# Spread of the last group's routed expert sum over ScalarE, GpSimd and VectorE, with earlier final probability transposes and a reordered FFN step in the closing frames

A Trainium2 kernel in raw Bass, reviewed for correctness before it was run.

## The reference

~~~python
import numpy as np
import jax
import jax.numpy as jnp
def _softmax(x, axis=-1):
    return jax.nn.softmax(x, axis=axis)
def _gelu(x):
    return jax.nn.gelu(x, approximate=True)
def _silu(x):
    return jax.nn.silu(x)
def _sigmoid(x):
    return jax.nn.sigmoid(x)
def _layernorm(x, axis=-1, eps=1e-05):
    m = jnp.mean(x, axis=axis, keepdims=True)
    v = jnp.var(x, axis=axis, keepdims=True)
    return (x - m) / jnp.sqrt(v + eps)
def _scatter_add(tgt, idx, src, axis=0):
    return tgt.at[idx].add(src)
def _segment_sum(src, seg, n):
    return jax.ops.segment_sum(src, seg, n)
kernel_name = 'mk_xattn_ffn_d1_seqx_r8_025cda'
def setup_inputs(seed: int=0):
    np.random.seed(seed)
    _w = jnp.asarray
    def _rec_inputs():
        import jax
        import jax.numpy as jnp
        _rk = jax.random.key(seed)
        x = 0.002226 + 0.9996 * jax.random.normal(jax.random.fold_in(_rk, 1), (128, 64, 128), jnp.float32)
        _lenS = 64 - jax.random.randint(jax.random.fold_in(_rk, 7), (128,), 0, max(1, 64 // 4) + 1, jnp.int32)
        _lenS2 = 64 - jax.random.randint(jax.random.fold_in(_rk, 8), (128,), 0, max(1, 64 // 4) + 1, jnp.int32)
        _ctx_1024P = jax.random.normal(jax.random.fold_in(_rk, 11), (128, 16, 128), jnp.float32)
        _ctx_1024c = jax.random.dirichlet(jax.random.fold_in(_rk, 511), 0.3 * jnp.ones((16,), jnp.float32), (128, 64))
        _ctx_1024t = jnp.einsum('bsk,bkd->bsd', _ctx_1024c, _ctx_1024P)
        _ctx_1024t = _ctx_1024t * jax.lax.rsqrt(jnp.mean(jnp.square(_ctx_1024t)) + 1e-12) * 0.953939
        ctx_1024 = -0.000125008 + 0.999885 * (_ctx_1024t + 0.3 * jax.random.normal(jax.random.fold_in(_rk, 611), (128, 64, 128), jnp.float32))
        _validS = jnp.arange(64)[None, :] < _lenS[:, None]
        _validS2 = jnp.arange(64)[None, :] < _lenS2[:, None]
        _causal = jnp.tril(jnp.ones((64, 64), dtype=bool))
        mask_BxS2_ik0 = jnp.where(jnp.broadcast_to(_validS2[:, :], (128, 64)), 0, 1).astype(jnp.int32)
        return (x, ctx_1024, mask_BxS2_ik0)
    x, ctx_1024, mask_BxS2_ik0 = _rec_inputs()
    def _L0_xattn_setup():
        import jax, jax.numpy as jnp
        import numpy as np
        LN_EPS = 1e-05
        def layer_norm(x, w, b):
            mu = jnp.mean(x, axis=-1, keepdims=True)
            var = jnp.mean(jnp.square(x - mu), axis=-1, keepdims=True)
            return (x - mu) * jax.lax.rsqrt(var + LN_EPS) * w + b
        key = jax.random.key(seed)
        ks = jax.random.split(key, 8)
        B, F, Q, D = (8, 512, 64, 128)
        H, DH = (16, 64)
        inner = H * DH
        s = 1.0 / np.sqrt(D)
        return {'features': jax.random.normal(ks[0], (B, F, D), jnp.float32), 'latents': jax.random.normal(ks[1], (B, Q, D), jnp.float32), 'key_attention_mask': jax.random.randint(ks[2], (B, F), 0, 2, jnp.int32), 'ln_m_w': jnp.ones((D,), jnp.float32), 'ln_m_b': jnp.zeros((D,), jnp.float32), 'ln_l_w': jnp.ones((D,), jnp.float32), 'ln_l_b': jnp.zeros((D,), jnp.float32), 'Wq': jax.random.normal(ks[3], (D, inner), jnp.float32) * s, 'Wk': jax.random.normal(ks[4], (D, inner), jnp.float32) * s, 'Wv': jax.random.normal(ks[5], (D, inner), jnp.float32) * s, 'Wo': jax.random.normal(ks[6], (inner, D), jnp.float32) * (1.0 / np.sqrt(inner))}
    _L0_xattn_all = _L0_xattn_setup()
    _L0_xattn_in = {k: v for k, v in _L0_xattn_all.items() if k in ('ln_m_w', 'ln_m_b', 'ln_l_w', 'ln_l_b', 'Wq', 'Wk', 'Wv', 'Wo')}
    del _L0_xattn_all
    def _L0_ffn_setup():
        import jax, jax.numpy as jnp
        import numpy as np
        B, S, D = (1, 256, 128)
        E, K, H = (8, 2, 64)
        HS = 128
        key = jax.random.key(seed)
        ks = jax.random.split(key, 8)
        sc = lambda fan_in: 1.0 / np.sqrt(fan_in)
        return {'x': jax.random.normal(ks[0], (B, S, D), jnp.float32), 'gate_w': jax.random.normal(ks[1], (D, E), jnp.float32) * sc(D), 'w1': jax.random.normal(ks[2], (E, D, H), jnp.float32) * sc(D), 'w3': jax.random.normal(ks[3], (E, D, H), jnp.float32) * sc(D), 'w2': jax.random.normal(ks[4], (E, H, D), jnp.float32) * sc(H), 'ws1': jax.random.normal(ks[5], (D, HS), jnp.float32) * sc(D), 'ws3': jax.random.normal(ks[6], (D, HS), jnp.float32) * sc(D), 'ws2': jax.random.normal(ks[7], (HS, D), jnp.float32) * sc(HS)}
    _L0_ffn_all = _L0_ffn_setup()
    _L0_ffn_in = {k: v for k, v in _L0_ffn_all.items() if k in ('gate_w', 'w1', 'w3', 'w2', 'ws1', 'ws3', 'ws2')}
    del _L0_ffn_all
    return {'x': x, 'ctx_1024': ctx_1024, 'mask_BxS2_ik0': mask_BxS2_ik0, 'L0_xattn_ln_m_w': _L0_xattn_in['ln_m_w'], 'L0_xattn_ln_m_b': _L0_xattn_in['ln_m_b'], 'L0_xattn_ln_l_w': _L0_xattn_in['ln_l_w'], 'L0_xattn_ln_l_b': _L0_xattn_in['ln_l_b'], 'L0_xattn_Wq': _L0_xattn_in['Wq'], 'L0_xattn_Wk': _L0_xattn_in['Wk'], 'L0_xattn_Wv': _L0_xattn_in['Wv'], 'L0_xattn_Wo': _L0_xattn_in['Wo'], 'L0_ffn_gate_w': _L0_ffn_in['gate_w'], 'L0_ffn_w1': _L0_ffn_in['w1'], 'L0_ffn_w3': _L0_ffn_in['w3'], 'L0_ffn_w2': _L0_ffn_in['w2'], 'L0_ffn_ws1': _L0_ffn_in['ws1'], 'L0_ffn_ws3': _L0_ffn_in['ws3'], 'L0_ffn_ws2': _L0_ffn_in['ws2']}
def reference(x, ctx_1024, mask_BxS2_ik0, L0_xattn_ln_m_w, L0_xattn_ln_m_b, L0_xattn_ln_l_w, L0_xattn_ln_l_b, L0_xattn_Wq, L0_xattn_Wk, L0_xattn_Wv, L0_xattn_Wo, L0_ffn_gate_w, L0_ffn_w1, L0_ffn_w3, L0_ffn_w2, L0_ffn_ws1, L0_ffn_ws3, L0_ffn_ws2):
    import jax
    import jax.numpy as jnp
    def _L0_xattn_ref(features, latents, key_attention_mask, ln_m_w, ln_m_b, ln_l_w, ln_l_b, Wq, Wk, Wv, Wo):
        import jax, jax.numpy as jnp
        import numpy as np
        LN_EPS = 1e-05
        def layer_norm(x, w, b):
            mu = jnp.mean(x, axis=-1, keepdims=True)
            var = jnp.mean(jnp.square(x - mu), axis=-1, keepdims=True)
            return (x - mu) * jax.lax.rsqrt(var + LN_EPS) * w + b
        H, DH = (16, 64)
        B, F, D = features.shape
        Q = latents.shape[1]
        scale = DH ** (-0.5)
        x = layer_norm(features, ln_m_w, ln_m_b)
        lat = layer_norm(latents, ln_l_w, ln_l_b)
        q = (lat @ Wq).reshape(B, Q, H, DH).transpose(0, 2, 1, 3)
        kv_in = jnp.concatenate([x, lat], axis=1)
        k = (kv_in @ Wk).reshape(B, F + Q, H, DH).transpose(0, 2, 1, 3)
        v = (kv_in @ Wv).reshape(B, F + Q, H, DH).transpose(0, 2, 1, 3)
        q = q * scale
        sim = jnp.einsum('bhqd,bhfd->bhqf', q, k)
        full_mask = jnp.concatenate([key_attention_mask, jnp.ones((B, Q), key_attention_mask.dtype)], axis=1)
        sim = jnp.where(full_mask[:, None, None, :] == 0, -jnp.inf, sim)
        sim = sim - jax.lax.stop_gradient(jnp.max(sim, axis=-1, keepdims=True))
        alphas = jax.nn.softmax(sim, axis=-1)
        out = jnp.einsum('bhqf,bhfv->bhqv', alphas, v)
        out = out.transpose(0, 2, 1, 3).reshape(B, Q, H * DH)
        return out @ Wo
    def _L0_ffn_ref(x, gate_w, w1, w3, w2, ws1, ws3, ws2):
        import jax, jax.numpy as jnp
        import numpy as np
        B, S, D = (1, 256, 128)
        E, K, H = (8, 2, 64)
        HS = 128
        b, s, d = x.shape
        xt = x.reshape(-1, d)
        T = xt.shape[0]
        scores = jax.nn.sigmoid(xt @ gate_w)
        top_scores, top_idx = jax.lax.top_k(scores, K)
        top_scores = top_scores / jnp.sum(top_scores, axis=-1, keepdims=True)
        dense = jnp.zeros((T, E), xt.dtype).at[jnp.arange(T)[:, None], top_idx].set(top_scores)
        h = jax.nn.silu(jnp.einsum('td,edh->teh', xt, w1)) * jnp.einsum('td,edh->teh', xt, w3)
        y = jnp.einsum('teh,ehd->ted', h, w2)
        routed = jnp.einsum('ted,te->td', y, dense)
        shared = jax.nn.silu(xt @ ws1) * (xt @ ws3) @ ws2
        return (shared + routed).reshape(b, s, d)
    x = x + _L0_xattn_ref(ctx_1024, _layernorm(x, axis=-1), mask_BxS2_ik0, L0_xattn_ln_m_w, L0_xattn_ln_m_b, L0_xattn_ln_l_w, L0_xattn_ln_l_b, L0_xattn_Wq, L0_xattn_Wk, L0_xattn_Wv, L0_xattn_Wo)
    x = x + _L0_ffn_ref(_layernorm(x, axis=-1), L0_ffn_gate_w, L0_ffn_w1, L0_ffn_w3, L0_ffn_w2, L0_ffn_ws1, L0_ffn_ws3, L0_ffn_ws2)
    return x
_drawn_inputs = setup_inputs
def setup_inputs(seed=0):
    import zlib
    import numpy as np
    out = dict(_drawn_inputs(seed))
    spreads = {'L0_xattn_ln_m_w': (1.0, 0.2),
     'L0_xattn_ln_m_b': (0.0, 0.1),
     'L0_xattn_ln_l_w': (1.0, 0.2),
     'L0_xattn_ln_l_b': (0.0, 0.1)}
    factors = {}
    for name, (base, spread) in spreads.items():
        noise = np.random.default_rng([zlib.crc32(name.encode()), seed]).standard_normal(out[name].shape)
        drawn = base * np.exp(spread * noise) if base else spread * noise
        out[name] = jnp.asarray(drawn.astype(out[name].dtype))
    for name, factor in factors.items():
        out[name] = (out[name] * factor).astype(out[name].dtype)
    return out
~~~

## The kernel before

This version passed the check below.

Parts that the change does not touch are left out, as marked.

~~~python
import concourse.bass as bass
from concourse import mybir
from contextlib import ExitStack
def xattn_moe_ffn_kernel(nc, x, ctx, mask, ln_m_w, ln_m_b, ln_l_w, ln_l_b, Wq, Wk, Wv, Wo,
                         gate_w, w1, w3, w2, ws1, ws3, ws2, out):
    fp32 = mybir.dt.float32
    f32r = mybir.dt.float32r
    ALU = mybir.AluOpType
    ACT = mybir.ActivationFunctionType
    AX = mybir.AxisListType
    P = 128
    B, S, D = x.shape
    INNER = Wq.shape[1]
    DH = 64
    H = INNER // DH
    E, _, FH = w1.shape
    EPS = 1e-5
    SCALE = float(DH) ** -0.5
    BIG = 1e30
    GB = 4
    NG = B // GB
    GT = GB * S
    HALVES = 2 * GB
    PAIRS = 4
    NT = E * FH // P
    TT = GT // P
    QUAD = 32
    es = ExitStack()
    with es:
        def sb(name, shape, dt=fp32):
            return es.enter_context(nc.sbuf_tensor(name, shape, dt))
        def sem(name):
            return es.enter_context(nc.semaphore(name))
# ... lines 34 to 66 left out
        probsT_dram = [nc.dram_tensor(f"probsT_dram{n}", [P, PAIRS * P], fp32, kind="Internal").ap() for n in range(3)]
# ... lines 68 to 93 left out
        gates_dram = nc.dram_tensor("gates_dram", [E, GT], fp32, kind="Internal").ap()
# ... lines 95 to 98 left out
        with ExitStack() as setup_only:
            def su(name, shape):
                return setup_only.enter_context(nc.sbuf_tensor(name, shape, fp32))
# ... lines 102 to 110 left out
        banks = [es.enter_context(nc.psum_tensor(f"bank{n}", [P, 512], fp32)) for n in range(8)]
# ... lines 112 to 169 left out
        H_in_psum = sem("H_in_psum")
        tanh_done = sem("tanh_done")
        silu_done = sem("silu_done")
        h_prod_done = sem("h_prod_done")
        h_routed_done = sem("h_routed_done")
        y_in_psum = sem("y_in_psum")
        out_ready = sem("out_ready")
        last_y_in_psum = sem("last_y_in_psum")
        last_sum = sem("last_sum")
        GATE_STEPS = 12
        KV_STEPS = 6
        X2_STEPS = 4
        PROJ_HEADS = (0, 2, 4, 6, 8, 12, 16)
        HT = NT + 1
        LAST = NG + 1
        BY_DMA = HALVES * NG - 3
        END_PROJ_HEADS = (0, 2, 4, 6, 8, 16, 16)
        block = es.enter_context(nc.Block())
        def after(eng, semaphore, count):
# ... lines 189 to 192 left out
                frame(i // 2, i % 2)
        def has(j, c, first, last):
            return not isinstance(j, int) or first <= 2 * j + c <= last
        def bank_heads(q):
            return slice(8 * (q // 2) + q % 2, 8 * (q // 2) + 8, 2)
        def has_half(s):
            return 0 <= s < HALVES * NG
        def turned_by_dma(s):
            return 0 <= s < BY_DMA
        def key_order(s):
            flat = probs[s % 4][:, :, :, :].rearrange("p c r k -> p (c r k)")
            return flat.rearrange("p (r k) -> p r k", r=PAIRS)
        def query_chunk(j, p, k):
            ahead = 1 if k >= 1 else 0
            return ((k + 7) % HALVES, ahead) if has(j, p, -ahead, NG - 1 - ahead) else None
        def query_chunk_before(j, p, k):
            if k == 0:
                return (6, 0) if has(j, p, 0, NG - 1) else None
            return query_chunk(j, p, k - 1)
        def head_columns(cT, hd):
            return cT.rearrange("p b t (h q) -> p b t h q", h=8)[:, :, hd // 8, hd % 8, :]
# ... lines 214 to 224 left out
        def x1_half(i):
            return 5 if i == NG else 7
        def ffn_bank(i, r):
            return S_ps[0] if i == LAST and r in (0, 2) else H_ps
        def last_bank(r, a=0):
            return (C_ps[0], C_ps[1], T_ps, S_ps[1], X_ps)[NT if r == NT else 2 * (r % 2) + a]
        def last_cols(r, t):
            return slice(GT * (r // 2) + D * t, GT * (r // 2) + D * (t + 1))
        def ffn_tile(j, p, k):
            i = 2 * j + p
            if not has(j, p, 2, NG + 1):
# ... lines 236 to 240 left out
        def _(sp):
# ... lines 242 to 281 left out
            def frame(j, p):
                i = 2 * j + p
                for k in range(HALVES):
# ... lines 285 to 300 left out
                    if k == 6 and i == NG:
                        sp.wait_ge(gate_step, GATE_STEPS * (NG - 1))
                        sp.wait_ge(gates_loaded, 32 * (NG - 2))
                        for a in range(P // QUAD):
                            sp.dma_start(gates_dram.rearrange("e (t a q) -> e t a q", t=TT, a=P // QUAD)[:, :, a, :],
                                         g_denseT[QUAD * a:QUAD * a + E, :, :]).then_inc(gates_stored, 16)
                    if k == 7 and has(j, p, 2, NG):
                        sp.wait_ge(gates_stored, 64 * (i - 1))
                        after(sp, h_routed_done, NT * (i - 2))
                        for a in range(2):
                            sp.dma_start(gates[FH * a:FH * (a + 1), :, :],
                                         gates_dram.rearrange("(r a) t -> a r t", a=2)[a, :, :].partition_broadcast(FH)
                                         ).then_inc(gates_loaded, 16)
                if i == NG + 2:
                    store_out(i)
            def store_out(i):
                after(sp, out_ready, i - 2)
                sp.dma_start(out.rearrange("b s d -> (b s) d")[bass.ds(GT * (i - 3), GT), :].rearrange("(t q) d -> q t d", q=P),
                             out_sb[(i - 1) % 2][:, :, :]).then_inc(out_stored[(i - 1) % 2], 16)
            frames(sp, frame)
            for n in range(2):
                sp.wait_ge(out_stored[n], 16 * (NG // 2))
        @block.gpsimd
        def _(pool):
            for n, (ap, value) in enumerate((
# ... lines 326 to 329 left out
                    (mask_add[0][:, :, :], 0.0), (mask_add[1][:, :, :], 0.0))):
                nc.gpsimd.memset(ap, value).then_inc(const_set, 1)
                pool.wait_ge(const_set, n + 1)
            nc.gpsimd.affine_select(out=ident[:, :], in_=ident[:, :], compare_op=ALU.not_equal, fill=1.0,
                                    base=0, pattern=[[-1, P]], channel_multiplier=1).then_inc(consts_ready, 1)
            nc.gpsimd.affine_select(out=before[:, :, :], in_=before[:, :, :], compare_op=ALU.is_gt, fill=0.0,
                                    base=0, pattern=[[1, E], [-1, E]], channel_multiplier=0).then_inc(const_set, 1)
            def keys(j, c, steps):
                g, par = 2 * j + c, c % 2
                step = KV_STEPS * g
                if 1 in steps:
                    pool.wait_ge(kv_mv_done, g + 1)
                    nc.gpsimd.tensor_scalar(kv_ve[:, :], kv_mv[:, :, 1], var_mul[:, 0:1], var_add[:, 0:1],
                                            ALU.mult, ALU.add).then_inc(kv_step, 1)
                    pool.wait_ge(kv_step, step + 1)
                    nc.gpsimd.tensor_tensor(kv_r[:, :], kv_ve[:, :], minus_half[:, :], ALU.pow).then_inc(kv_step, 1)
                if 3 in steps:
                    pool.wait_ge(kv_step, step + 2)
                    nc.gpsimd.tensor_tensor(kv_n[:, :, :], kv_raw[par][:, :, :],
                                            kv_mv[:, :, 0].unsqueeze(2).broadcast_to([P, GB, D]),
                                            ALU.subtract).then_inc(kv_step, 1)
                if 4 in steps:
                    pool.wait_ge(kv_step, step + 3)
                    nc.gpsimd.tensor_tensor(kv_n[:, :, :], kv_n[:, :, :], kv_r[:, :].unsqueeze(2).broadcast_to([P, GB, D]),
                                            ALU.mult).then_inc(kv_step, 1)
                if 5 in steps:
                    pool.wait_ge(kv_step, step + 4)
                    if isinstance(j, int) and g == 0:
                        pool.wait_ge(ln_w_loaded, 64)
                    nc.gpsimd.tensor_tensor(kv_n[:, :, :], kv_n[:, :, :],
                                            ln_w_bc[:, :].unsqueeze(1).broadcast_to([P, GB, D]), ALU.mult).then_inc(kv_step, 1)
                if 6 in steps:
                    pool.wait_ge(kv_step, step + 5)
                    after(pool, C_in_psum, HALVES * (g - 2))
                    nc.gpsimd.tensor_tensor(kv_f[g % 3][:, :, :], kv_n[:, :, :],
                                            ln_b_bc[:, :].unsqueeze(1).broadcast_to([P, GB, D]), ALU.add).then_inc(kv_step, 1)
            def center(i):
                step = X2_STEPS * (i - 1)
                after(pool, x2T_in_psum, i - 1)
                nc.gpsimd.tensor_tensor(x2[:, :, :], x1_of(i)[:, :, :],
                                        x1_mv[:, :, 0].unsqueeze(2).broadcast_to([P, TT, D]),
                                        ALU.subtract).then_inc(x2_step, 1)
                pool.wait_ge(x2_step, step + 3)
                nc.gpsimd.tensor_tensor(x2[:, :, :], x2[:, :, :], x1_r[:, :].unsqueeze(2).broadcast_to([P, TT, D]),
                                        ALU.mult).then_inc(x2_step, 1)
            def frame(j, p):
                i = 2 * j + p
                for k in range(HALVES):
                    e = HALVES * i + k
                    if has_half(e):
                        n = e % 4
                        pool.wait_ge(rdenom_ready, e + 1)
                        by_pair = (probs[n][:, :, :, :].rearrange("p c r k -> p r c k") if e < BY_DMA else
                                   key_order(e).rearrange("p r (c k) -> p r c k", k=QUAD))
                        nc.gpsimd.tensor_tensor(by_pair, by_pair,
                                                rdenom[n][:, :].unsqueeze(2).unsqueeze(3).broadcast_to([P, PAIRS, P // QUAD, QUAD]),
                                                ALU.mult).then_inc(probs_ready, 1)
                    if k in (2, 3) and has(j, p, 3, NG + 1):
                        if k == 2:
                            pool.wait_ge(gates_loaded, 32 * (i - 2))
                            pool.wait_ge(h_prod_done, HT * (i - 2))
                        for r in (0, 1) if k == 2 else (2, 3):
                            nc.gpsimd.tensor_tensor(h[1 - p][:, r, :], h[1 - p][:, r, :], gates[:, r, :],
                                                    ALU.mult).then_inc(h_routed_done, 1)
                    if k == 0 and has(j, p, 2, NG):
                        center(i - 1)
                    if has(j, p, -2, NG - 3):
                        keys(j, p + 2, {3: (1, 2), 4: (3,), 5: (4,), 6: (5,), 7: (6,)}.get(k, ()))
                    if k == x1_half(i) and has(j, p, 1, NG):
                        step = X2_STEPS * (i - 1)
                        pool.wait_ge(x1_step, 3 * i)
                        nc.gpsimd.tensor_scalar(x1_ve[:, :], x1_mv[:, :, 1], 1.0, eps_col[:, 0:1],
                                                ALU.mult, ALU.add).then_inc(x2_step, 1)
                        pool.wait_ge(x2_step, step + 1)
                        nc.gpsimd.tensor_tensor(x1_r[:, :], x1_ve[:, :], minus_half[:, 0:TT],
                                                ALU.pow).then_inc(x2_step, 1)
                        if i == NG:
                            center(i)
            frames(pool, frame)
        @block.scalar
        def _(act):
            nc.scalar.dma_start(wv_raw[:, :], Wv).then_inc(wvo_loaded, 16)
            nc.scalar.dma_start(wo_raw[:, :, :], Wo.rearrange("(c p) n -> p c n", p=P)).then_inc(wvo_loaded, 16)
            for n in (1, 3, 5):
                act.wait_ge(wT_in_psum, n + 1)
                nc.scalar.copy(wT[n // 2][:, 4:8, :], banks[n][:, :].rearrange("p (c d) -> p c d", c=4)
                               ).then_inc(wT_act_ready, 1)
            for q in range(8):
                act.wait_ge(MV_in_psum, q + 1)
                nc.scalar.mul(MV_hi[q // 4][:, bank_heads(q % 4), :], banks[q][:, :].rearrange("p (h d) -> p h d", h=4),
                              -SCALE if q < 4 else 1.0).then_inc(MV_hi_ready, 1)
            def project(i):
                act.wait_ge(W_in_psum, i)
                after(act, attn_in_psum, i - 1)
                nc.scalar.copy(attnT[:, :], W_ps).then_inc(attnT_ready, 1)
            def frame(j, p):
                i = 2 * j + p
                for k in range(HALVES):
# ... lines 428 to 431 left out
                    if tile is not None:
                        n = tile[1]
                        act.wait_ge(H_in_psum, n + 1)
                        after(act, silu_done, n)
                        nc.scalar.activation(h_tanh[:, :], ffn_bank(i, tile[0])[:, 0:GT], ACT.Tanh, scale=0.5).then_inc(tanh_done, 1)
                    chunk = query_chunk_before(j, p, k)
                    if chunk is not None:
                        c, ahead = chunk
                        act.wait_ge(t_in_psum, e + 7)
                        after(act, S_in_psum, HALVES * (i + ahead - 1) + (4 if c < 4 else 8))
                        nc.scalar.copy(tT[:, :, 2 * c:2 * c + 2, :].rearrange("p b h q -> p h b q"),
                                       query_bank(c, e - 1)[:, :].rearrange("p (h b q) -> p h b q", h=2, b=GB)).then_inc(t_ready, 1)
                    if has_half(e - 4):
                        c = e - 4
                        g, kl = c // HALVES, c % HALVES
                        act.wait_ge(C_in_psum, c + 1)
                        if kl == 0:
                            after(act, W_in_psum, g - 1)
                        nc.scalar.copy(by_quad(cT_hi[g % 2][:, kl % 4, kl // 4, :]),
                                       C_ps[c % 2][:, :].rearrange("p (a r q) -> p a r q", r=PAIRS, q=QUAD)).then_inc(cT_hi_ready, 1)
                    if i == NG and k < 3:
                        c = BY_DMA + k
                        act.wait_ge(last_pT_in_psum, k + 1)
                        act.wait_ge(C_in_psum, c - 2)
                        nc.scalar.copy(pT[c % 3][:, :].rearrange("p (a r q) -> p r a q", r=PAIRS, q=QUAD),
                                       S_ps[k % 2][:, :].rearrange("p (r a q) -> p r a q", r=PAIRS, q=QUAD)
                                       ).then_inc(last_pT_ready, 1)
                    if k == 2 and has(j, p, 2, NG + 1):
                        act.wait_ge(gate_in_psum, i - 1)
                        after(act, gate_step, GATE_STEPS * (i - 3) + 1)
                        nc.scalar.activation(g_exp[:, :, :], X_ps[:, 0:TT * E].rearrange("p (t e) -> p t e", e=E),
                                             ACT.Exp, scale=-1.0).then_inc(gate_exp_done, 1)
                    if k == attn_half(i) and has(j, p, 1, NG - 1):
                        project(i)
                    if k == 1 and has(j, p, 2, NG + 1):
                        act.wait_ge(x2T_in_psum, i - 1)
                        after(act, gate_in_psum, i - 2)
                        nc.scalar.copy(x2T[:, :], X_ps[:, 0:GT]).then_inc(x2T_ready, 1)
                        after(act, H_in_psum, HT * (i - 2))
                        nc.scalar.copy(x2T_hi[:, :], X_ps[:, 0:GT]).then_inc(x2T_hi_ready, 1)
                    if k == 0 and has(j, p, -1, NG - 2):
                        act.wait_ge(kvT_in_psum, i + 2)
                        after(act, S_in_psum, HALVES * i)
                        nc.scalar.copy(kvT[1 - p][:, :, :], X_ps[:, :].rearrange("p (b f) -> p b f", b=GB)
# ... lines 476 to 480 left out
                    if has_half(e + 1):
                        c = e + 1
                        for r in range(PAIRS):
                            act.wait_ge(logits_ready, PAIRS * c + r + 1)
                            if r == 0:
                                after(act, probsT_ready, c - 3)
                            nc.scalar.activation(probs[c % 4][:, :, r, :] if c < BY_DMA else
                                                 key_order(c)[:, r, :].rearrange("p (c k) -> p c k", k=QUAD),
                                                 logits[c % 2][:, r, :].rearrange("p (c k) -> p c k", k=QUAD),
                                                 ACT.Exp, bias=neg_max[c % 2][:, r:r + 1], scale=-1.0,
                                                 accum_out=denom[c % 4][:, r:r + 1]).then_inc(exp_done, 1)
                    if k == 6 and has(j, p, 2, NG - 1):
                        act.wait_ge(gate_step, GATE_STEPS * (i - 1))
                        after(act, gates_loaded, 32 * (i - 2))
                        for a in range(P // QUAD):
                            nc.scalar.dma_start(gates_dram.rearrange("e (t a q) -> e t a q", t=TT, a=P // QUAD)[:, :, a, :],
                                                g_denseT[QUAD * a:QUAD * a + E, :, :]).then_inc(gates_stored, 16)
            frames(act, frame)
        @block.vector
        def _(dve):
            def ffn_constants(k):
                n = k % 2
                stage = w13_stage[n][:, :].rearrange("p (t f) -> p t f", f=P)
                if k == 0:
                    dve.wait_ge(ffn_w_loaded, 7 * 16)
                if k in (0, 1):
                    nc.vector.tensor_copy(w13_hi[:, n, :, :], stage).then_inc(dve_consts, 1)
# ... lines 508 to 511 left out
                if k == 4:
                    nc.vector.tensor_scalar(w2_sb[:, :, :], w2_sb[:, :, :], 0.5, None, ALU.mult).then_inc(dve_consts, 1)
            def convert_mask(j, c):
                g, par = 2 * j + c, c % 2
                dve.wait_ge(mask_loaded[par], 16 * (j + c // 2 + 1))
                after(dve, logits_ready, PAIRS * HALVES * (g - 1))
                nc.vector.tensor_scalar(mask_add[par][:, :, 0:S], mask_raw[par][:, :, :], 0.0, BIG,
                                        ALU.is_equal, ALU.mult).then_inc(mask_ready, 1)
            def gate(i, steps):
                step = GATE_STEPS * (i - 1)
                other = g_score[:, :, :].unsqueeze(2).broadcast_to([P, TT, E, E])
                own = g_score[:, :, :].unsqueeze(3).broadcast_to([P, TT, E, E])
                if 1 in steps:
                    dve.wait_ge(gate_exp_done, i)
                    nc.vector.tensor_scalar(g_one[:, :, :], g_exp[:, :, :], 1.0, None, ALU.add).then_inc(gate_step, 1)
                if 2 in steps:
                    dve.wait_ge(gate_step, step + 1)
                    nc.vector.reciprocal(g_score[:, :, :], g_one[:, :, :]).then_inc(gate_step, 1)
                if 3 in steps:
                    dve.wait_ge(gate_step, step + 2)
                    nc.vector.tensor_tensor(g_gt[:, :, :, :], other, own, ALU.is_gt).then_inc(gate_step, 1)
                if 4 in steps:
                    nc.vector.tensor_tensor(g_eq[:, :, :, :], other, own, ALU.is_equal).then_inc(gate_step, 1)
                if 5 in steps:
                    dve.wait_ge(gate_step, step + 4)
                    nc.vector.tensor_tensor(g_tie[:, :, :, :], g_eq[:, :, :, :],
                                            before[:, :, :].unsqueeze(1).broadcast_to([P, TT, E, E]),
                                            ALU.mult).then_inc(gate_step, 1)
                if 6 in steps:
                    dve.wait_ge(gate_step, step + 5)
                    nc.vector.tensor_tensor(g_ahead[:, :, :, :], g_gt[:, :, :, :], g_tie[:, :, :, :],
                                            ALU.add).then_inc(gate_step, 1)
                if 7 in steps:
                    dve.wait_ge(gate_step, step + 6)
                    nc.vector.reduce_sum(g_rank[:, :, :], g_ahead[:, :, :, :], AX.X).then_inc(gate_step, 1)
                if 8 in steps:
                    dve.wait_ge(gate_step, step + 7)
                    nc.vector.scalar_tensor_tensor(g_keep[:, :, :], g_rank[:, :, :], 2.0, g_score[:, :, :],
                                                   ALU.is_lt, ALU.mult).then_inc(gate_step, 1)
                if 9 in steps:
                    dve.wait_ge(gate_step, step + 8)
                    nc.vector.reduce_sum(g_sum[:, :], g_keep[:, :, :], AX.X).then_inc(gate_step, 1)
                if 10 in steps:
                    dve.wait_ge(gate_step, step + 9)
                    nc.vector.reciprocal(g_rsum[:, :], g_sum[:, :]).then_inc(gate_step, 1)
                if 11 in steps:
                    dve.wait_ge(gate_step, step + 10)
                    nc.vector.tensor_tensor(g_dense[:, :, 0:E], g_keep[:, :, :],
                                            g_rsum[:, :].unsqueeze(2).broadcast_to([P, TT, E]), ALU.mult).then_inc(gate_step, 1)
                if 12 in steps:
                    dve.wait_ge(gate_step, step + 11)
                    after(dve, gates_stored, 64 * (i - 1))
                    nc.vector.transpose(g_denseT[:, :, :], g_dense[:, :, :]).then_inc(gate_step, 1)
            def last_outputs(p, r):
                if r == NT:
                    y = last_bank(r)
                    dve.wait_ge(last_y_in_psum, 1)
                    dve.wait_ge(out_stored[p], 16 * (NG // 2 - 1))
                    nc.vector.tensor_tensor(out_sb[p][:, :, :], y[:, 0:GT].rearrange("p (t d) -> p t d", t=TT),
                                            x1_of(NG)[:, :, :], ALU.add).then_inc(last_sum, 1)
                    return
                dve.wait_ge(last_y_in_psum, r + 2)
                dve.wait_ge(gate_step, GATE_STEPS * NG - 1)
                for a in range(2):
                    for t in range(TT):
                        dve.wait_ge(last_sum, max(1, 4 * r + 2 * a + t))
                        last = nc.vector.scalar_tensor_tensor(
                            out_sb[p][:, t, :], last_bank(r, a)[:, last_cols(r, t)],
                            g_dense[:, t, 2 * r + a:2 * r + a + 1], out_sb[p][:, t, :], ALU.mult, ALU.add)
                        last.then_inc(last_sum if (r, a, t) != (3, 1, 1) else out_ready, 1)
            def frame(j, p):
                i = 2 * j + p
                def gate_part(*steps):
                    if has(j, p, 2, NG + 1):
                        gate(i - 1, steps)
                for k in range(HALVES):
                    e = HALVES * i + k
                    if has_half(e + 1):
                        c = e + 1
                        g, kl = c // HALVES, c % HALVES
                        dve.wait_ge(S_in_psum, c + 1)
                        if kl == 0:
                            dve.wait_ge(mask_ready, g + 1)
                        after(dve, exp_done, PAIRS * (c - 1))
                        for r in range(PAIRS):
                            nc.vector.tensor_tensor_reduce(
                                out=logits[c % 2][:, r, :], in0=S_ps[c % 2][:, P * r:P * (r + 1)],
# ... lines 599 to 601 left out
                    if has_half(e):
                        n = e % 4
                        dve.wait_ge(exp_done, PAIRS * (e + 1))
                        after(dve, probs_ready, e - 3)
                        nc.vector.reciprocal(rdenom[n][:, :], denom[n][:, :]).then_inc(rdenom_ready, 1)
                    if turned_by_dma(e - 1):
# ... lines 608 to 611 left out
                        nc.vector.transpose(probsT[c % 2][:, :], probs[c % 4][:, :, :, :].rearrange("p c r k -> p (c r k)")
                                            ).then_inc(probsT_ready, 1)
                    if k == (7 if i < LAST else 4) and has(j, p, 3, NG + 1):
                        dve.wait_ge(y_in_psum, i - 2)
                        after(dve, out_stored[1 - p], 16 * (j + (p - 3) // 2))
                        nc.vector.tensor_tensor(out_sb[1 - p][:, :, :], Y_ps.rearrange("p (t d) -> p t d", t=TT),
                                                x1[1 - p][:, :, :], ALU.add).then_inc(out_ready, 1)
                    if k in (3, 4) and i < LAST:
                        gate_part({3: 2, 4: 8}[k])
                    tile = ffn_tile(j, p, k - 1) if k else None
                    if tile is not None:
                        r, n = tile
                        dve.wait_ge(tanh_done, n + 1)
                        after(dve, h_prod_done, n)
                        nc.vector.scalar_tensor_tensor(h_silu[:, :], h_tanh[:, :], 1.0, ffn_bank(i, r)[:, 0:GT],
                                                       ALU.add, ALU.mult).then_inc(silu_done, 1)
                        dve.wait_ge(silu_done, n + 1)
                        after(dve, y_in_psum, i - 3)
                        nc.vector.tensor_tensor(h[p][:, r, :], h_silu[:, :], ffn_bank(i, r)[:, 256:256 + GT],
                                                ALU.mult).then_inc(h_prod_done, 1)
                    if k in (3, 4) and i < LAST:
                        gate_part(*{3: (3, 4), 4: (9,)}[k])
                    if k in (3, 4) and i < LAST:
                        gate_part({3: 5, 4: 10}[k])
                    if has_half(e - 4):
                        c = e - 4
                        g, kl = c // HALVES, c % HALVES
                        dve.wait_ge(cT_hi_ready, c + 1)
                        if kl == 0:
# ... lines 641 to 647 left out
                    if k == x1_half(i) and has(j, p, 1, NG):
# ... lines 649 to 652 left out
                        nc.vector.tensor_tensor(x1_of(i)[:, :, :], X_ps[:, 0:GT].rearrange("p (t d) -> p t d", t=TT),
                                                x_res[1 - p][:, :, :], ALU.add).then_inc(x1_step, 1)
                        dve.wait_ge(x1_step, step + 1)
                        for t in range(TT):
                            last = nc.vector.bn_stats(x1_bn[:, t, :], x1_of(i)[:, t, :])
                        last.then_inc(x1_step, 1)
                        dve.wait_ge(x1_step, step + 2)
                        after(dve, x2_step, X2_STEPS * (i - 1))
                        for t in range(TT):
                            last = nc.vector.bn_aggr(x1_mv[:, t, :], x1_bn[:, t, :])
                        last.then_inc(x1_step, 1)
                    if k == 1 and has(j, p, 2, NG + 1):
                        dve.wait_ge(x2T_hi_ready, i - 1)
                        after(dve, H_in_psum, HT * (i - 2))
                        nc.vector.tensor_tensor(x2T_lo[:, :], X_ps[:, 0:GT], x2T_hi[:, :].bitcast(fp32),
                                                ALU.subtract).then_inc(x2T_lo_ready, 1)
                    if k == 0 and has(j, p, -1, NG - 2):
                        dve.wait_ge(latT_hi_ready, i + 2)
                        after(dve, t_in_psum, HALVES * i)
                        nc.vector.tensor_tensor(latT_lo[1 - p][:, :, :],
                                                X_ps[:, :].rearrange("p (b f) -> p b f", b=GB)[:, :, S:P],
# ... lines 674 to 701 left out
            for q in range(8):
                dve.wait_ge(MV_hi_ready, q + 1)
                heads = bank_heads(q % 4)
                nc.vector.scalar_tensor_tensor(MV_lo[q // 4][:, heads, :], banks[q][:, :].rearrange("p (h d) -> p h d", h=4),
                                               -SCALE if q < 4 else 1.0, MV_hi[q // 4][:, heads, :].bitcast(fp32),
                                               ALU.mult, ALU.subtract).then_inc(MV_lo_ready, 1)
            dve.wait_ge(const_set, 12)
            frames(dve, frame, first=-1)
        @block.tensor
        def _(pe):
# ... lines 712 to 733 left out
            def matmul3(dst, w_hi, w_lo, m_hi, m_lo, first=True, last=True):
                nc.tensor.matmul(dst, w_hi, m_hi, start=first, stop=False)
                nc.tensor.matmul(dst, w_hi, m_lo, start=False, stop=False)
                return nc.tensor.matmul(dst, w_lo, m_hi, start=False, stop=last)
            def expert_outputs(p, t):
                for n in range(HT):
                    last = nc.tensor.matmul(Y_ps[:, D * t:D * (t + 1)], h[1 - p][:, n, P * t:P * (t + 1)],
                                            w2_sb[:, n, :], start=n == 0, stop=n == HT - 1)
                return last
            def last_outputs(p, r):
                if r in (2, 3):
                    pe.wait_ge(last_sum, 4 * r - 3)
                pe.wait_ge(h_prod_done, HT * NG if r == 3 else HT * (NG - 1) + 1 + (r + 1) % HT)
                for t in range(TT):
                    if r == NT:
                        last = nc.tensor.matmul(last_bank(r)[:, D * t:D * (t + 1)], h[p][:, r, P * t:P * (t + 1)], w2_sb[:, r, :],
                                                start=True, stop=True)
                    else:
                        for a in range(2):
                            rows = slice(FH * a, FH * (a + 1))
                            last = nc.tensor.matmul(last_bank(r, a)[:, last_cols(r, t)],
                                                    h[p][rows, r, P * t:P * (t + 1)], w2_sb[rows, r, :], start=True, stop=True)
                last.then_inc(last_y_in_psum, 1)
            def frame(j, p):
                i = 2 * j + p
                for k in range(HALVES):
                    e = HALVES * i + k
                    if k == 7 and has(j, p, 3, NG):
                        expert_outputs(p, 1).then_inc(y_in_psum, 1)
                    if has_half(e - 4):
                        c = e - 4
                        g, kl = c // HALVES, c % HALVES
                        if turned_by_dma(c):
                            pe.wait_ge(pT_loaded[c % 3], 64 * (c // 3 + 1))
                        else:
                            pe.wait_ge(last_pT_ready, c - BY_DMA + 1)
                        if kl == 0:
                            pe.wait_ge(kv_step, KV_STEPS * (g + 1))
                        after(pe, cT_lo_ready, c - 1)
                        nc.tensor.matmul(C_ps[c % 2][:, :], kv_f[g % 3][:, kl % 4, :], pT[c % 3][:, :],
                                         start=True, stop=True).then_inc(C_in_psum, 1)
                    if i == NG and k < 3:
                        c = BY_DMA + k
                        pe.wait_ge(probs_ready, c + 1)
                        pe.wait_ge(logits_ready, PAIRS * HALVES * NG)
                        if k == 2:
                            pe.wait_ge(last_pT_ready, 1)
                        for r in range(PAIRS):
                            last = nc.tensor.transpose(S_ps[k % 2][:, P * r:P * (r + 1)], key_order(c)[:, r, :], ident[:, :])
                        last.then_inc(last_pT_in_psum, 1)
                    if has_half(e + 2):
                        c = e + 2
                        g, kl = c // HALVES, c % HALVES
                        if kl == 0:
                            pe.wait_ge(kvT_ready, g + 1)
                        if kl in (0, 4):
                            pe.wait_ge(t_ready, c + 4)
                        after(pe, logits_ready, PAIRS * (c - 1))
# ... lines 792 to 854 left out
                    if tile is not None:
                        r, n = tile
                        after(pe, h_prod_done, n if i < LAST or r == NT else n - 1)
                        if i == LAST and r == 0:
                            pe.wait_ge(logits_ready, PAIRS * HALVES * NG)
                        if n == 0:
                            pe.wait_ge(dve_consts, 5)
# ... lines 862 to 865 left out
                    if i == LAST and k == 3:
                        pe.wait_ge(h_routed_done, NT * (i - 2))
                        pe.wait_ge(out_ready, i - 3)
                        expert_outputs(p, 0)
                        expert_outputs(p, 1).then_inc(y_in_psum, 1)
                    if i == LAST:
                        if k == 3:
# ... lines 873 to 880 left out
_INS = ['x', 'ctx_1024', 'mask_BxS2_ik0', 'L0_xattn_ln_m_w', 'L0_xattn_ln_m_b', 'L0_xattn_ln_l_w', 'L0_xattn_ln_l_b',
        'L0_xattn_Wq', 'L0_xattn_Wk', 'L0_xattn_Wv', 'L0_xattn_Wo', 'L0_ffn_gate_w', 'L0_ffn_w1', 'L0_ffn_w3',
        'L0_ffn_w2', 'L0_ffn_ws1', 'L0_ffn_ws3', 'L0_ffn_ws2']
def kernel(**inputs):
# ... lines 885 to 890 left out
    for name in _INS:
        a = _np.ascontiguousarray(inputs[name])
        arrays[f"in_{name}"] = a
        args.append(nc.dram_tensor(f"in_{name}", a.shape, _mybir.dt.from_np(a.dtype), kind="ExternalInput").ap())
    out = nc.dram_tensor("out_0", arrays["in_x"].shape, _mybir.dt.float32, kind="ExternalOutput").ap()
# ... lines 896 to 899 left out
~~~

## The change

The change shortens the tail of the kernel. In the last frame VectorE keeps token tile 0 of the gated expert sum. ScalarE scales token tile 1 out of PSUM into the now idle `x2` buffer, and GpSimd adds it to `out_sb`, tied together by `last_scaled` and `last_added`. In frame `NG` the three PE transposes of the last probabilities are issued in halves 0 and 1 instead of 0 to 2, and VectorE computes the residual `x1` before the FFN hidden product of half 5.

~~~diff
--- before.py
+++ after.py
@@ -175,8 +175,10 @@
         y_in_psum = sem("y_in_psum")
         out_ready = sem("out_ready")
         last_y_in_psum = sem("last_y_in_psum")
         last_sum = sem("last_sum")
+        last_scaled = sem("last_scaled")
+        last_added = sem("last_added")
         GATE_STEPS = 12
         KV_STEPS = 6
         X2_STEPS = 4
         PROJ_HEADS = (0, 2, 4, 6, 8, 12, 16)
@@ -198,8 +200,10 @@
         def has_half(s):
             return 0 <= s < HALVES * NG
         def turned_by_dma(s):
             return 0 <= s < BY_DMA
+        def last_turns(i, k):
+            return {0: (0, 1), 1: (2,)}.get(k, ()) if i == NG else ()
         def key_order(s):
             flat = probs[s % 4][:, :, :, :].rearrange("p c r k -> p (c r k)")
             return flat.rearrange("p (r k) -> p r k", r=PAIRS)
         def query_chunk(j, p, k):
@@ -311,8 +315,9 @@
                             sp.dma_start(gates[FH * a:FH * (a + 1), :, :],
                                          gates_dram.rearrange("(r a) t -> a r t", a=2)[a, :, :].partition_broadcast(FH)
                                          ).then_inc(gates_loaded, 16)
                 if i == NG + 2:
+                    sp.wait_ge(last_added, 8)
                     store_out(i)
             def store_out(i):
                 after(sp, out_ready, i - 2)
                 sp.dma_start(out.rearrange("b s d -> (b s) d")[bass.ds(GT * (i - 3), GT), :].rearrange("(t q) d -> q t d", q=P),
@@ -404,8 +409,17 @@
                         nc.gpsimd.tensor_tensor(x1_r[:, :], x1_ve[:, :], minus_half[:, 0:TT],
                                                 ALU.pow).then_inc(x2_step, 1)
                         if i == NG:
                             center(i)
+                    if i == LAST and k >= 4:
+                        last_adds(p, k - 4)
+            def last_adds(p, r):
+                pool.wait_ge(last_sum, 1)
+                for a in range(2):
+                    n = 2 * r + a
+                    pool.wait_ge(last_scaled, n + 1)
+                    after(pool, last_added, n)
+                    nc.gpsimd.tensor_tensor(out_sb[p][:, 1, :], out_sb[p][:, 1, :], x2[:, a, :], ALU.add).then_inc(last_added, 1)
             frames(pool, frame)
         @block.scalar
         def _(act):
             nc.scalar.dma_start(wv_raw[:, :], Wv).then_inc(wvo_loaded, 16)
@@ -448,14 +462,14 @@
                         if kl == 0:
                             after(act, W_in_psum, g - 1)
                         nc.scalar.copy(by_quad(cT_hi[g % 2][:, kl % 4, kl // 4, :]),
                                        C_ps[c % 2][:, :].rearrange("p (a r q) -> p a r q", r=PAIRS, q=QUAD)).then_inc(cT_hi_ready, 1)
-                    if i == NG and k < 3:
-                        c = BY_DMA + k
-                        act.wait_ge(last_pT_in_psum, k + 1)
+                    for n in last_turns(i, k):
+                        c = BY_DMA + n
+                        act.wait_ge(last_pT_in_psum, n + 1)
                         act.wait_ge(C_in_psum, c - 2)
                         nc.scalar.copy(pT[c % 3][:, :].rearrange("p (a r q) -> p r a q", r=PAIRS, q=QUAD),
-                                       S_ps[k % 2][:, :].rearrange("p (r a q) -> p r a q", r=PAIRS, q=QUAD)
+                                       S_ps[n % 2][:, :].rearrange("p (r a q) -> p r a q", r=PAIRS, q=QUAD)
                                        ).then_inc(last_pT_ready, 1)
                     if k == 2 and has(j, p, 2, NG + 1):
                         act.wait_ge(gate_in_psum, i - 1)
                         after(act, gate_step, GATE_STEPS * (i - 3) + 1)
@@ -488,14 +502,24 @@
                                                  key_order(c)[:, r, :].rearrange("p (c k) -> p c k", k=QUAD),
                                                  logits[c % 2][:, r, :].rearrange("p (c k) -> p c k", k=QUAD),
                                                  ACT.Exp, bias=neg_max[c % 2][:, r:r + 1], scale=-1.0,
                                                  accum_out=denom[c % 4][:, r:r + 1]).then_inc(exp_done, 1)
+                    if i == LAST:
+                        for r in {5: (0,), 6: (1,), 7: (2, 3)}.get(k, ()):
+                            last_scales(r)
                     if k == 6 and has(j, p, 2, NG - 1):
                         act.wait_ge(gate_step, GATE_STEPS * (i - 1))
                         after(act, gates_loaded, 32 * (i - 2))
                         for a in range(P // QUAD):
                             nc.scalar.dma_start(gates_dram.rearrange("e (t a q) -> e t a q", t=TT, a=P // QUAD)[:, :, a, :],
                                                 g_denseT[QUAD * a:QUAD * a + E, :, :]).then_inc(gates_stored, 16)
+            def last_scales(r):
+                act.wait_ge(last_y_in_psum, r + 2)
+                act.wait_ge(gate_step, GATE_STEPS * NG - 1)
+                for a in range(2):
+                    n = 2 * r + a
+                    after(act, last_added, n - 1)
+                    nc.scalar.mul(x2[:, a, :], last_bank(r, a)[:, last_cols(r, 1)], g_dense[:, 1, n:n + 1]).then_inc(last_scaled, 1)
             frames(act, frame)
         @block.vector
         def _(dve):
             def ffn_constants(k):
@@ -572,19 +596,28 @@
                     return
                 dve.wait_ge(last_y_in_psum, r + 2)
                 dve.wait_ge(gate_step, GATE_STEPS * NG - 1)
                 for a in range(2):
-                    for t in range(TT):
-                        dve.wait_ge(last_sum, max(1, 4 * r + 2 * a + t))
-                        last = nc.vector.scalar_tensor_tensor(
-                            out_sb[p][:, t, :], last_bank(r, a)[:, last_cols(r, t)],
-                            g_dense[:, t, 2 * r + a:2 * r + a + 1], out_sb[p][:, t, :], ALU.mult, ALU.add)
-                        last.then_inc(last_sum if (r, a, t) != (3, 1, 1) else out_ready, 1)
+                    dve.wait_ge(last_sum, 2 * r + a + 1)
+                    nc.vector.scalar_tensor_tensor(
+                        out_sb[p][:, 0, :], last_bank(r, a)[:, last_cols(r, 0)],
+                        g_dense[:, 0, 2 * r + a:2 * r + a + 1], out_sb[p][:, 0, :], ALU.mult, ALU.add
+                        ).then_inc(last_sum if (r, a) != (3, 1) else out_ready, 1)
             def frame(j, p):
                 i = 2 * j + p
                 def gate_part(*steps):
                     if has(j, p, 2, NG + 1):
                         gate(i - 1, steps)
+                def hidden(k):
+                    r, n = ffn_tile(j, p, k - 1)
+                    dve.wait_ge(tanh_done, n + 1)
+                    after(dve, h_prod_done, n)
+                    nc.vector.scalar_tensor_tensor(h_silu[:, :], h_tanh[:, :], 1.0, ffn_bank(i, r)[:, 0:GT],
+                                                   ALU.add, ALU.mult).then_inc(silu_done, 1)
+                    dve.wait_ge(silu_done, n + 1)
+                    after(dve, y_in_psum, i - 3)
+                    nc.vector.tensor_tensor(h[p][:, r, :], h_silu[:, :], ffn_bank(i, r)[:, 256:256 + GT],
+                                            ALU.mult).then_inc(h_prod_done, 1)
                 for k in range(HALVES):
                     e = HALVES * i + k
                     if has_half(e + 1):
                         c = e + 1
@@ -617,19 +650,10 @@
                         nc.vector.tensor_tensor(out_sb[1 - p][:, :, :], Y_ps.rearrange("p (t d) -> p t d", t=TT),
                                                 x1[1 - p][:, :, :], ALU.add).then_inc(out_ready, 1)
                     if k in (3, 4) and i < LAST:
                         gate_part({3: 2, 4: 8}[k])
-                    tile = ffn_tile(j, p, k - 1) if k else None
-                    if tile is not None:
-                        r, n = tile
-                        dve.wait_ge(tanh_done, n + 1)
-                        after(dve, h_prod_done, n)
-                        nc.vector.scalar_tensor_tensor(h_silu[:, :], h_tanh[:, :], 1.0, ffn_bank(i, r)[:, 0:GT],
-                                                       ALU.add, ALU.mult).then_inc(silu_done, 1)
-                        dve.wait_ge(silu_done, n + 1)
-                        after(dve, y_in_psum, i - 3)
-                        nc.vector.tensor_tensor(h[p][:, r, :], h_silu[:, :], ffn_bank(i, r)[:, 256:256 + GT],
-                                                ALU.mult).then_inc(h_prod_done, 1)
+                    if k and ffn_tile(j, p, k - 1) is not None and (i, k) != (NG, 5):
+                        hidden(k)
                     if k in (3, 4) and i < LAST:
                         gate_part(*{3: (3, 4), 4: (9,)}[k])
                     if k in (3, 4) and i < LAST:
                         gate_part({3: 5, 4: 10}[k])
@@ -660,8 +684,10 @@
                         after(dve, x2_step, X2_STEPS * (i - 1))
                         for t in range(TT):
                             last = nc.vector.bn_aggr(x1_mv[:, t, :], x1_bn[:, t, :])
                         last.then_inc(x1_step, 1)
+                    if (i, k) == (NG, 5):
+                        hidden(k)
                     if k == 1 and has(j, p, 2, NG + 1):
                         dve.wait_ge(x2T_hi_ready, i - 1)
                         after(dve, H_in_psum, HT * (i - 2))
                         nc.vector.tensor_tensor(x2T_lo[:, :], X_ps[:, 0:GT], x2T_hi[:, :].bitcast(fp32),
@@ -741,9 +767,10 @@
                                             w2_sb[:, n, :], start=n == 0, stop=n == HT - 1)
                 return last
             def last_outputs(p, r):
                 if r in (2, 3):
-                    pe.wait_ge(last_sum, 4 * r - 3)
+                    pe.wait_ge(last_sum, 2 * r - 1)
+                    pe.wait_ge(last_scaled, 2 * r - 2)
                 pe.wait_ge(h_prod_done, HT * NG if r == 3 else HT * (NG - 1) + 1 + (r + 1) % HT)
                 for t in range(TT):
                     if r == NT:
                         last = nc.tensor.matmul(last_bank(r)[:, D * t:D * (t + 1)], h[p][:, r, P * t:P * (t + 1)], w2_sb[:, r, :],
@@ -771,16 +798,16 @@
                             pe.wait_ge(kv_step, KV_STEPS * (g + 1))
                         after(pe, cT_lo_ready, c - 1)
                         nc.tensor.matmul(C_ps[c % 2][:, :], kv_f[g % 3][:, kl % 4, :], pT[c % 3][:, :],
                                          start=True, stop=True).then_inc(C_in_psum, 1)
-                    if i == NG and k < 3:
-                        c = BY_DMA + k
+                    for n in last_turns(i, k):
+                        c = BY_DMA + n
                         pe.wait_ge(probs_ready, c + 1)
                         pe.wait_ge(logits_ready, PAIRS * HALVES * NG)
-                        if k == 2:
+                        if n == 2:
                             pe.wait_ge(last_pT_ready, 1)
                         for r in range(PAIRS):
-                            last = nc.tensor.transpose(S_ps[k % 2][:, P * r:P * (r + 1)], key_order(c)[:, r, :], ident[:, :])
+                            last = nc.tensor.transpose(S_ps[n % 2][:, P * r:P * (r + 1)], key_order(c)[:, r, :], ident[:, :])
                         last.then_inc(last_pT_in_psum, 1)
                     if has_half(e + 2):
                         c = e + 2
                         g, kl = c // HALVES, c % HALVES
~~~

## The check

The check is the build for the chip, then a run in the instruction-level simulator with its race detector on. The run must end, and the outputs must be finite and agree with the reference within bounds. The ways it can end:

A. it passes
B. a data race: two accesses to the same memory (SBUF, PSUM or DRAM) that nothing orders, a PSUM bank conflict among them
C. a semaphore race: a wait that different increments can meet, or an increment or clear that is not ordered with a wait and can change what the wait sees
D. deadlock or hang: instructions wait on each other for ever, whether the build finds the cycle, the simulator stops, or the run times out
E. NaN or inf turns up in an output or on the way
F. wrong values: finite, but they differ from the reference by more than the check allows
G. a read of memory that was never written or still holds another tile's data, or an access out of bounds
H. the build refuses the kernel: no space, an operand or instruction that the hardware rules do not allow, or a check of the builder such as low-precision accumulation
I. the chip stops the program with an error

## The review, before the run

Constants: NG=32, LAST=33, HALVES=8, BY_DMA=253, NT=4, HT=5, TT=2.

**PSUM banks of the last outputs (least trust).** For each (r, a), VectorE reads `last_bank(r, a)[:, last_cols(r, 0)]` and ScalarE reads `last_bank(r, a)[:, last_cols(r, 1)]`. These are disjoint columns of one bank. Both engines start from `wait_ge(last_y_in_psum, r + 2)`, and nothing orders them against each other.
- The Trainium skill's PSUM page says two engines in one bank and quadrant collide on the chip even when both only read. The chip would therefore object.
- No byte is shared and neither access writes. A detector that needs a write in the pair stays silent; one that pairs any two engines on a bank reports it.
- No visible line of the old kernel has such an unordered read pair, so its pass does not settle the question.

**PE reuse of those banks.** r=2 returns to `C_ps`, and r=3 to `T_ps` and `S_ps[1]`.
- `last_sum >= 2r-1` gives 3 and 5. The value is 1 after the shared sum and gains one per (r, a), so 3 means r=0 was read by VectorE and 5 means r=1 was.
- `last_scaled >= 2r-2` gives 2 and 4, which covers ScalarE's reads. Safe.

**`x2` reuse.** PE's last read of `x2` precedes `x2T_in_psum` = 32. ScalarE waits for that in frame 33, half 1, before `last_scales` in half 5.
- Slot a=n%2 is rewritten after `last_added >= n-1`, so add n-2 has finished.
- GpSimd reads after `last_scaled >= n+1`. Safe.

**`out_sb[1]`.** VectorE writes both token tiles, then increments `last_sum` to 1. GpSimd waits for 1 and touches only tile 1; VectorE then touches only tile 0.
- GpSimd's own chain is ordered by `after(pool, last_added, n)`.
- VectorE's waits are 1 to 8. Seven of its eight steps raise `last_sum`, and the eighth raises `out_ready` to 32.
- The store waits `last_added >= 8` and `out_ready >= 32`. Safe.

**`g_dense`.** ScalarE waits `gate_step >= 383`, which is step 11 of the last group. Nothing visible writes it later. Safe.

**Last-frame cycles.** ScalarE blocks in half 5 on PE's r=0 output, which needs only the first two hidden tiles. Their tanh comes earlier in ScalarE's order.
- The last tanh, in half 6, precedes `last_scales(1)`.
- PE's r=3 waits for that scale and for all hidden tiles. No cycle is visible.
- GpSimd's h products in halves 2 and 3 come before its adds.

**Earlier transposes.** PE needs `probs_ready` 254, 255 and 256, all produced in frame 31, plus `logits_ready` 1024.
- n=0 and n=1 use different `S_ps` banks. n=2 reuses `S_ps[0]` after `last_pT_ready >= 1`.
- ScalarE's `C_in_psum, c - 2` is 251, 252 and 253. The last comes from PE's half 0, before ScalarE's half 1.
- The C matmuls in halves 1, 2 and 3 still wait for 1, 2 and 3. Safe.

**Moved `hidden(5)` in frame NG.** It now follows `x1`, which needs the attention output. PE's tile in half 5 waits for this `h_prod_done`.
- There is a cycle only if PE issues that attention product after its half-5 tile, or if ScalarE projects after its half-6 tanh.
- The omitted PE block stands before the tile block, and `END_PROJ_HEADS` finishes the heads early, so the order looks right. The lines themselves are not shown.

**Semaphores.** Each new one has a single incrementing engine and only monotone waits.

**Build and numerics.** `scalar.mul` takes a `[P,1]` fp32 scale; ScalarE's scale operand may be per partition. GpSimd touches only SBUF. Splitting multiply and add changes at most the rounding. Shapes are all `[128,128]`.

The semaphore chains close. What remains is whether unordered reads of one bank by two engines count as a conflict. An ordinary ordering check compares accesses with a write among them, and those are all ordered.

Chances: A 0.53, B 0.34, C 0.01, D 0.05, E 0.01, F 0.02, G 0.01, H 0.02, I 0.01

Forecast: A

## The result

The version failed with a data race.

~~~text
PsumBankConflict: PSUM bank conflict (core 0): DVE READ(bank1) and the earlier Activation READ(bank1) both use PSUM bank 1, partitions 0-31, and nothing orders them: the earlier instruction is Activation instruction #2024 and engine DVE is only synchronized with Activation instructions through #2022. Two engines may not access one 2048-byte PSUM bank within the same 32-partition quadrant at the same time, reads included and whether or not their bytes overlap (here partitions 0-127 on Activation and 0-127 on DVE): the bank is one single-ported RAM per partition and the hardware does not arbitrate. On trn2 the NEFF runs to completion and NRT reports TRAINIUM_NC_ERROR_TYPE_PSUM_COLLISION (NRT_EXEC_COMPLETED_WITH_ERR, code 1004), a colliding read can return corrupted data and a colliding Activation or DVE write is mostly dropped; measured for every pairing of a PE write, an Activation read or write and a DVE read or write in one block, clean across quadrants and across banks. Order the two with a semaphore wait, or put them on different banks. (neuron-cc's scheduler fences such pairs, in a pass concourse does not run; Tile serializes the accesses to each PSUM bank.)
Prior Instruction I-8970 : ACT Activation wait:S[gate_step]>=383 out=[dt.float32@x2_set:[[256, 128], [1, 128]]] in=[dt.float32@bank1_set+128:[[512, 128], [1, 128]], 0, dt.float32@g_dense_set+32:[[64, 128], [1, 1]], 0] func=ActivationFunctionType.Identity  update:S[last_scaled]++1
Current Instruction I-15467 : DVE TensorScalarPtr wait:S[last_sum]>=1 out=[dt.float32@out_sb1_set:[[256, 128], [1, 128]]] in=[dt.float32@bank1_set:[[512, 128], [1, 128]], dt.float32@g_dense_set:[[64, 128], [1, 1]], dt.float32@out_sb1_set:[[256, 128], [1, 128]]] op0=AluOpType.mult reverse0=False op1=AluOpType.add reverse1=False apply_transpose=False is_tensor_scalar_addr=False is_scalar_tensor_tensor=True is_tensor_tensor_scan=False negate_second_output=False  update:S[last_sum]++1
~~~

## The repair

A later version passed the same check. Against the failing version:

~~~diff
--- before.py
+++ after.py
@@ -511,18 +511,22 @@
                         after(act, gates_loaded, 32 * (i - 2))
                         for a in range(P // QUAD):
                             nc.scalar.dma_start(gates_dram.rearrange("e (t a q) -> e t a q", t=TT, a=P // QUAD)[:, :, a, :],
                                                 g_denseT[QUAD * a:QUAD * a + E, :, :]).then_inc(gates_stored, 16)
             def last_scales(r):
                 act.wait_ge(last_y_in_psum, r + 2)
                 act.wait_ge(gate_step, GATE_STEPS * NG - 1)
                 for a in range(2):
                     n = 2 * r + a
+                    if n < 7:
+                        act.wait_ge(last_sum, n + 2)
+                    else:
+                        act.wait_ge(out_ready, NG)
                     after(act, last_added, n - 1)
                     nc.scalar.mul(x2[:, a, :], last_bank(r, a)[:, last_cols(r, 1)], g_dense[:, 1, n:n + 1]).then_inc(last_scaled, 1)
             frames(act, frame)
         @block.vector
         def _(dve):
             def ffn_constants(k):
                 n = k % 2
                 stage = w13_stage[n][:, :].rearrange("p (t f) -> p t f", f=P)
                 if k == 0:
~~~

## Why

**The fault.** Before the change, VectorE alone read each `last_bank(r, a)`, for both token tiles, so no second engine read those banks during the gated sum. The change splits each bank between two engines:

- VectorE reads `last_bank(r, a)[:, last_cols(r, 0)]` inside `scalar_tensor_tensor`.
- ScalarE reads `last_bank(r, a)[:, last_cols(r, 1)]` inside `nc.scalar.mul`.

The columns are disjoint, but they lie in one 2 KiB bank and both reads span partitions 0-127.

**Why nothing orders them.** Both engines are released by PE through `wait_ge(last_y_in_psum, r + 2)`, and both wait for `gate_step` 12·32−1 = 383. VectorE then waits only on `last_sum`, which VectorE itself raises. ScalarE waits only on `last_added`, which GpSimd raises, and in `last_adds` GpSimd asks VectorE for no more than `last_sum` 1, the shared sum. So in step (r, a) neither engine waits for the other's read of that step.

PE's waits on `last_sum` 2r−1 and `last_scaled` 2r−2 order both engines' reads before the bank is written again. They do not order the two reads against each other. By the visible code, all eight (r, a) pairs lack an edge.

**The message.** The operands identify r=0, a=0. ScalarE reads `bank1_set+128`, which is `last_cols(0, 1)` = 0+128, with the scale at `g_dense_set+32`, tile 1 and expert 0. VectorE reads `bank1_set` at offset 0 with `g_dense_set` at offset 0, and waits `S[last_sum]>=1` = 2·0+0+1. Hence `last_bank(0, 0)`, that is `C_ps[0]`, is bank 1. ScalarE's read came first in this run, as Activation #2024, while DVE was synchronised with Activation only through #2022. The message names this one pair.

**The repair.** It adds one wait in `last_scales`, before the `mul`:

- For n < 7, `act.wait_ge(last_sum, n + 2)`. `last_sum` is 1 after the shared sum and gains one per VectorE step, so n+2 means that VectorE's step n has finished, its bank read included.
- For n = 7, `act.wait_ge(out_ready, NG)`. VectorE's last step raises `out_ready` instead. Frames 3 to 33 give 31 increments, and this step gives the 32nd.

ScalarE's read in step n now always follows VectorE's read of the same bank in step n. The reverse case is also covered. VectorE's step n+1 uses another bank than ScalarE's step n. When VectorE comes back to a bank at n+4, PE has first waited for `last_scaled` 2 (r=2) or 4 (r=3).

This cures the fault: it puts a real semaphore edge between the two reads, as the message asks. The engines still share the work, with ScalarE starting each step after VectorE has finished it, so that the two are on different banks.

**What had no part.** The earlier transposes under `last_turns`, the moved `hidden(5)`, the `x2` reuse, GpSimd's adds, PE's new waits and the store's `last_added` wait are all unchanged in the version that passes.

**Not settled.** Whether each of the other seven pairs would be reported by itself was not run. No run shows how much of the intended time saving the added waits give back.

## On a chip

Yes, where the two reads overlap in time. The Trainium skill's PSUM page measured that ScalarE and VectorE reads of one bank and quadrant, even of disjoint columns, raise a collision error (status 1004) and mostly return wrong data. That these two reads overlap on a chip is possible, since both wait for the same PE increment and nothing separates them after it, but it was not run there.

## The review in hindsight

The review found the cause and ranked it first: it named both reads, the shared bank, the common `last_y_in_psum` wait and the missing order. It then chose A.

The wrong step is its close: "An ordinary ordering check compares accesses with a write among them, and those are all ordered." That treats the detector as one over bytes. Nothing in the code supported this, and the review had just cited the PSUM rule that reads collide with reads and had said that "The chip would therefore object". A check built to the chip's rule must pair any two engines on a bank and quadrant.

The review rightly said that the old kernel's pass was neutral. The visible code still held a hint: in older pairs of ScalarE and VectorE reads of one bank, a wait separates them, as with `dve.wait_ge(x2T_hi_ready, i - 1)` before the `X_ps` read and `dve.wait_ge(tanh_done, n + 1)` before the `ffn_bank` read. Those waits also carry data, but the new pairs have no edge, and the review had found no such unordered pair in the old kernel's visible lines.

Its other conclusions about the semaphore chains agree with the repaired version, which kept those lines and passed.

## What to carry to other kernels

When work on one PSUM tile is split between ScalarE and VectorE, check order by bank and quadrant: disjoint columns do not help, and two reads count. A common wait on PE's semaphore releases both engines and orders neither against the other. Give one engine a wait on the other's step, as the repair does, or place the two halves in different banks; then check what orders the next use of each bank by either engine and by PE. Count that wait's last step separately when the producer raises a different semaphore there.
